# A change to a kernel

A Trainium2 kernel in Tile for eight cores. Each change is traced through the code before it is run; then its result is given, and at the end why.

## The inputs

From the reference program:

~~~python
kernel_name = 'mk_xattn_ffn_d2_seqx_r8_12bbb5'
~~~

The reference program's inputs, by name, type and shape, before any split over the cores:

~~~text
x: bfloat16 [4, 512, 128]
ctx_1024: bfloat16 [4, 32, 128]
L0_xattn_ln_m_g: bfloat16 [128]
L0_xattn_ln_m_b: bfloat16 [128]
L0_xattn_ln_l_g: bfloat16 [128]
L0_xattn_ln_l_b: bfloat16 [128]
L0_xattn_Wq: bfloat16 [128, 1024]
L0_xattn_Wkv: bfloat16 [128, 2048]
L0_xattn_Wout: bfloat16 [1024, 128]
L0_ffn_router_w: bfloat16 [128, 8]
L0_ffn_router_b: bfloat16 [8]
L0_ffn_w1: bfloat16 [8, 128, 1024]
L0_ffn_w2: bfloat16 [8, 512, 128]
L1_xattn_w_q: bfloat16 [128, 128]
L1_xattn_w_kv: bfloat16 [128, 16]
L1_xattn_w_concat: bfloat16 [128, 128]
L1_ffn_Wr: bfloat16 [128, 8]
L1_ffn_Wg: bfloat16 [8, 128, 256]
L1_ffn_Wu: bfloat16 [8, 128, 256]
L1_ffn_Wd: bfloat16 [8, 256, 128]
~~~

## The kernel

This version passes the check below.

~~~python
import concourse.bass as bass
import concourse.tile as tile
from concourse import mybir
F32 = mybir.dt.float32
F16 = mybir.dt.float16
BF16 = mybir.dt.bfloat16
ALU = mybir.AluOpType
ACTF = mybir.ActivationFunctionType
AX = mybir.AxisListType
PSUM = bass.MemoryType.PSUM
EPS = 1e-5
H = 16
def input_shard_spec():
    return {
        "x": (("core_a", "core_b"), None, None),
        "ctx_1024": (("core_a", "core_b"), None, None),
    }
def bc(ap, axis, shape):
    return ap.unsqueeze(axis).to_broadcast(shape)
def kernel(tc, ins, outs):
    nc = tc.nc
    V, S, G, T = nc.vector, nc.scalar, nc.gpsimd, nc.tensor
    x, ctx = ins["x"], ins["ctx_1024"]
    out = outs[0]
    with tc.tile_pool(name="w", bufs=1) as wp, \
         tc.tile_pool(name="act", bufs=1) as ap_, \
         tc.tile_pool(name="wk", bufs=2) as wk, \
         tc.tile_pool(name="ps", bufs=1, space=PSUM) as ps_:
        def pst(tag, dt=F32, n=None):
            n = n or (1024 if tag == "s" else 512)
            return ps_.tile([128, n], dt, name="ps_" + tag, tag=tag, bufs={"s": 2, "m": 2, "f": 1, "y": 1}[tag])
        xb = ap_.tile([128, 4, 128], BF16, name="xb")
        nc.sync.dma_start(out=xb[:].rearrange("p (h j) d -> p h j d", h=2),
                          in_=x[0].rearrange("(h p j) d -> p h j d", h=2, j=2))
        gbr = [wp.tile([2, 128], BF16, name="gbr%d" % i) for i in range(2)]
        gbn = ["ln_l_g", "ln_l_b", "ln_m_g", "ln_m_b"]
        wq = wp.tile([128, 1024], BF16, name="wq")
        wkv = wp.tile([128, 2048], BF16, name="wkv")
        cb = ap_.tile([32, 128], BF16, name="cb")
        def ld_gb(eng, i):
            eng.dma_start(out=gbr[i // 2][i % 2:i % 2 + 1, :], in_=ins["L0_xattn_" + gbn[i]][:].unsqueeze(0))
        ld_gb(nc.scalar, 0)
        ld_gb(nc.scalar, 1)
        nc.scalar.dma_start(out=wkv[:, 0:1024], in_=ins["L0_xattn_Wkv"][:, 0:1024])
        nc.sync.dma_start(out=wq[:], in_=ins["L0_xattn_Wq"][:, :])
        ld_gb(nc.sync, 2)
        ld_gb(nc.sync, 3)
        nc.sync.dma_start(out=cb[:], in_=ctx[0])
        nc.sync.dma_start(out=wkv[:, 1024:2048], in_=ins["L0_xattn_Wkv"][:, 1024:2048])
        wo = wp.tile([128, 8, 128], BF16, name="wo")
        nc.sync.dma_start(out=wo[:], in_=ins["L0_xattn_Wout"].rearrange("(c p) d -> p c d", p=128))
        par = nc.sync.partition_id() % 2
        xob = ap_.tile([128, 2, 128], BF16, name="xob")
        nc.sync.dma_start(out=xob[:], in_=x[0, bass.ds(par * 256, 256), :].rearrange("(p j) d -> p j d", j=2))
        l1kv = wp.tile([128, 16], BF16, name="l1kv")
        nc.sync.dma_start(out=l1kv[:], in_=ins["L1_xattn_w_kv"][:, :])
        l1q = wp.tile([128, 128], BF16, name="l1q")
        nc.sync.dma_start(out=l1q[:], in_=ins["L1_xattn_w_q"][:, :])
        l1o = wp.tile([128, 128], BF16, name="l1o")
        nc.sync.dma_start(out=l1o[:], in_=ins["L1_xattn_w_concat"][:, :])
        rw0 = wp.tile([128, 8], BF16, name="rw0")
        nc.sync.dma_start(out=rw0[:], in_=ins["L0_ffn_router_w"][:, :])
        rb0 = wp.tile([128, 8], BF16, name="rb0")
        nc.sync.dma_start(out=rb0[:], in_=ins["L0_ffn_router_b"][:].partition_broadcast(128))
        w1 = wp.tile([128, 8, 2, 128, 4], BF16, name="w1")
        for e in range(0, 8, 2):
            nc.sync.dma_start(out=w1[:, e:e + 2].rearrange("p e t q c -> p e (t q c)"),
                              in_=ins["L0_ffn_w1"][e:e + 2].rearrange("e p f -> p e f"))
        w2 = wp.tile([128, 8, 4, 128], BF16, name="w2")
        for e in range(0, 8, 4):
            nc.sync.dma_start(out=w2[:, e:e + 4].rearrange("p e c d -> p e (c d)"),
                              in_=ins["L0_ffn_w2"][e:e + 4].rearrange("e (p c) d -> p e (c d)", c=4))
        rwf = wp.tile([128, 2, 8], F32, name="rwf")
        rw1 = wp.tile([128, 8], BF16, name="rw1")
        nc.sync.dma_start(out=rw1[:], in_=ins["L1_ffn_Wr"][:, :])
        wg = wp.tile([128, 8, 128, 2], BF16, name="wg")
        nc.sync.dma_start(out=wg[:].rearrange("p e q c -> p e (q c)"), in_=ins["L1_ffn_Wg"].rearrange("e p f -> p e f"))
        wu = wp.tile([128, 8, 128, 2], BF16, name="wu")
        nc.sync.dma_start(out=wu[:].rearrange("p e q c -> p e (q c)"), in_=ins["L1_ffn_Wu"].rearrange("e p f -> p e f"))
        wd = wp.tile([128, 8, 2, 128], BF16, name="wd")
        nc.sync.dma_start(out=wd[:].rearrange("p e c d -> p e (c d)"),
                          in_=ins["L1_ffn_Wd"].rearrange("e (p c) d -> p e (c d)", c=2))
        warm = wp.tile([128, 512], F16, name="warm")
        V.memset(warm[:], 0.0)
        act0 = wp.tile([128, 1], F32, name="act0")
        S.activation(out=act0[:], in_=warm[:, 0:1], func=ACTF.Exp)
        idf = wp.tile([128, 128], F32, name="idf")
        G.memset(idf[:], 0.0)
        mhalf = wp.tile([128, 4], F32, name="mhalf")
        G.memset(mhalf[:], -0.5)
        G.affine_select(out=idf[:], in_=idf[:], compare_op=ALU.not_equal, fill=1.0, base=0,
                        pattern=[[-1, 128]], channel_multiplier=1)
        pwm = pst("f")
        def dummy(k, n=512):
            for i in range(k):
                T.matmul(pwm[:, 0:n], lhsT=warm[:, 0:128], rhs=warm[:, 0:n], start=True, stop=True)
        idb = wp.tile([128, 128], BF16, name="idb")
        qT = ap_.tile([128, 8, 256], F16, name="qT")
        kc = ap_.tile([128, 8, 4, 32], F16, name="kc")
        vx = ap_.tile([128, 4, 16, 65], F16, name="vx")
        vc = ap_.tile([128, 2, 2, 4, 65], F16, name="vc")
        def ln_stats(src, P, n, eps, name, mul=None):
            st = wk.tile([P, n, 6], F32, name="st" + name)
            mv = wk.tile([P, n, 2], F32, name="mv" + name)
            for i in range(n):
                V.bn_stats(st[:, i, :], src[:, i, :])
            for i in range(n):
                V.bn_aggr(mv[:, i, :], st[:, i, :])
            rs = wk.tile([P, n], F32, name="rs" + name)
            ve = wk.tile([P, n], F32, name="ve" + name)
            if mul is None:
                V.tensor_scalar(ve[:], mv[:, :, 1], eps, None, op0=ALU.add)
            else:
                V.tensor_scalar(ve[:], mv[:, :, 1], eps, mul, op0=ALU.add, op1=ALU.mult)
            G.tensor_tensor(out=rs[:], in0=ve[:], in1=mhalf[0:P, 0:n], op=ALU.pow)
            return mv, rs
        def ln_apply(dst, src, mv, rs, i):
            V.tensor_scalar(dst, src, mv[:, i, 0:1], rs[:, i:i + 1], op0=ALU.subtract, op1=ALU.mult)
        gbf = wp.tile([128, 4], F32, name="gbf")
        latT = ap_.tile([128, 512], F16, name="latT")
        def gb_cols(i):
            pgb = pst("m")
            T.matmul(pgb[:, 0:2], lhsT=gbr[i][:], rhs=idb[0:2, 0:2], start=True, stop=True)
            V.tensor_copy(gbf[:, 2 * i:2 * i + 2], pgb[:, 0:2])
        def latents():
            stx = []
            dummy(8)
            for h in range(2):
                stx.append(ln_stats(xb[:, 2 * h:2 * h + 2], 128, 2, EPS * EPS / (1.0 + EPS), "x%d" % h, 1.0 + EPS))
            V.tensor_copy(idb[:], idf[:])
            gb_cols(0)
            dummy(2)
            for h in range(2):
                pt = pst("s")
                for j in range(2):
                    zt = wk.tile([128, 128], F32, name="zt", bufs=4)
                    ln_apply(zt[:], xb[:, 2 * h + j, :], stx[h][0], stx[h][1], j)
                    T.transpose(pt[:, j * 128:(j + 1) * 128], zt[:], idf[:])
                dummy(1 + h)
                S.activation(out=latT[:, h * 256:(h + 1) * 256], in_=pt[:, 0:256], func=ACTF.Identity, scale=gbf[:, 0:1], bias=gbf[:, 1:2])
        parT = nc.tensor.partition_id() % 2
        kT = ap_.tile([128, 8, 512], F16, name="kT")
        qrhs = latT[:, bass.ds(parT * 256, 256)]
        vcp, scp = V.tensor_copy, S.copy
        ytag = [0]
        early = [True]
        def yf():
            ytag[0] += 1
            return pst(("fymm" if early[0] else "fy")[ytag[0] % (4 if early[0] else 2)])
        def q_proj(pp, ev):
            pq = yf()
            pqv = pq[:, 0:512].rearrange("p (i q) -> p i q", i=2)
            for i in range(2):
                p = 2 * pp + i
                T.matmul(pqv[:, i, :], lhsT=wq[:, p * 128:(p + 1) * 128], rhs=qrhs, start=True, stop=True)
            ev(qT[:, 2 * pp:2 * pp + 2, :], pqv)
        def k_proj(p, ev):
            pk = yf()
            T.matmul(pk[:], lhsT=wkv[:, p * 128:(p + 1) * 128], rhs=latT[:], start=True, stop=True)
            ev(kT[:, p, :], pk[:])
        def v_proj(i, hf, ev):
            pv = yf()
            T.matmul(pv[:], lhsT=latT[:, i * 128:(i + 1) * 128],
                     rhs=wkv[:, 1024 + hf * 512:1024 + (hf + 1) * 512], start=True, stop=True)
            ev(vx[:, i, 8 * hf:8 * hf + 8, 0:64], pv[:].rearrange("p (h d) -> p h d", d=64))
        idh = wp.tile([128, 128], F16, name="idh")
        msk = wp.tile([128, 4], F32, name="msk")
        ctxT = ap_.tile([128, 4, 32], F16, name="ctxT")
        def ctx_ln():
            V.tensor_copy(idh[:], idf[:])
            V.reduce_sum(out=msk[:], in_=idf[:].rearrange("p (r j) -> p r j", j=32), axis=AX.X)
            mvc, rsc = ln_stats(cb[:].unsqueeze(1), 32, 1, EPS, "c")
            zc = wk.tile([32, 128], F32, name="zc")
            return zc, mvc, rsc
        cl = []
        def ctx_z():
            zc, mvc, rsc = cl
            ln_apply(zc[:], cb[:], mvc, rsc, 0)
            gb_cols(1)
        def ctx_T():
            ptc = pst("m")
            T.transpose(ptc[:, 0:32], cl[0][:], idf[0:32, 0:32])
            V.tensor_scalar(ctxT[:], bc(ptc[:, 0:32], 1, [128, 4, 32]), gbf[:, 2:3], gbf[:, 3:4], op0=ALU.mult, op1=ALU.add)
        def ctx_k():
            pkc = pst("m")
            pkcv = pkc[:, 0:256].rearrange("p (c k) -> p c k", c=8)
            for p in range(8):
                T.matmul(pkcv[:, p, :], lhsT=wkv[:, p * 128:(p + 1) * 128], rhs=ctxT[:, 0, :], start=True, stop=True)
            for sl in range(4):
                V.tensor_copy(kc[:, sl:8:4, sl, :], pkcv[:, sl:8:4, :])
        def ctx_v(hf):
            if hf == 0:
                G.tensor_copy(vc[:, :, :, :, 64].rearrange("p a b r -> p (a b) r"), bc(msk[:], 1, [128, 4, 4]))
            pvc = pst("m")
            T.matmul(pvc[:], lhsT=ctxT[:].rearrange("p r k -> p (r k)"),
                     rhs=wkv[:, 1024 + hf * 512:1024 + (hf + 1) * 512], start=True, stop=True)
            pvcv = pvc[:].rearrange("p (s b d) -> p s b d", s=4, b=2)
            for b in range(2):
                V.tensor_tensor(out=vc[:, hf, b, :, 0:64], in0=pvcv[:, :, b, :], in1=bc(msk[:], 2, [128, 4, 64]), op=ALU.mult)
        mine = ap_.tile([128, 2, 128], BF16, name="mine")
        every = ap_.tile([128, 8, 256], BF16, name="every")
        rall = ap_.tile([128, 2, 16], F32, name="rall")
        rall1 = ap_.tile([128, 2, 16], F32, name="rall1")
        on = [ap_.tile([128, 16, 64], F16, name="on%d" % t) for t in range(2)]
        oT = [ap_.tile([128, 8, 128], F16, name="oT%d" % t) for t in range(2)]
        def scores(t, g, i, pt_):
            q0 = t * 128
            p = 2 * g + i
            ps = pst("s")
            psv = ps[:].rearrange("p (h k q) -> p h k q", h=2, k=4)
            for kt in range(4):
                for h in range(2):
                    r = slice(64 * h, 64 * h + 64)
                    T.matmul(psv[:, h, kt, :], lhsT=kT[r, p, kt * 128:(kt + 1) * 128], rhs=qT[r, p, q0:q0 + 128], start=True, stop=True)
            S.activation(out=pt_[:, 2 * i:2 * i + 2], in_=psv, func=ACTF.Exp, scale=0.125)
        def scores_c(t, gg):
            q0 = t * 128
            px = pst("s")[:].rearrange("p (h c q) -> p h c q", h=2, q=128)[:, :, 0, :]
            for i in range(4):
                p = 4 * gg + i
                for h in range(2):
                    r = slice(64 * h, 64 * h + 64)
                    T.matmul(px[:, h], lhsT=kc[r, p].rearrange("p s k -> p (s k)"), rhs=qT[r, p, q0:q0 + 128], start=(i == 0), stop=(i == 3))
            ptc_ = wk.tile([128, 2, 128], F16, name="ptc_", bufs=4)
            S.activation(out=ptc_[:], in_=px, func=ACTF.Exp, scale=0.125)
            return ptc_
        def pv(t, g, pt_, ptc_):
            po = pst("m")
            for i in range(4):
                for kt in range(4):
                    T.matmul(po[:, i * 65:(i + 1) * 65], lhsT=pt_[:, i, kt, :], rhs=vx[:, kt, 4 * g + i, :],
                             start=(kt == 0 and i == 0), stop=False, skip_group_check=True)
            for b in range(2):
                T.matmul(po[:, 0:260].rearrange("p (i b d) -> p i b d", i=2, b=2)[:, :, b, :], lhsT=ptc_[:, b, :],
                         rhs=vc[:, g // 2, b, 2 * (g % 2):2 * (g % 2) + 2, :], start=False, stop=(b == 1), skip_group_check=True)
            pov = po[:, 0:260].rearrange("p (i d) -> p i d", d=65)
            rc = rall[:, t, 4 * g:4 * g + 4]
            V.reciprocal(rc, pov[:, :, 64])
            V.tensor_tensor(out=on[t][:, 4 * g:4 * g + 4, :], in0=pov[:, :, 0:64], in1=bc(rc, 2, [128, 4, 64]), op=ALU.mult)
        def o_tr(t, g):
            pT = pst("m", F16, 1024)
            for i in range(2):
                T.transpose(pT[:, i * 128:(i + 1) * 128], on[t][:, 4 * g + 2 * i:4 * g + 2 * i + 2, :].rearrange("p h d -> p (h d)"), idh[:])
            V.tensor_copy(oT[t][:, 2 * g:2 * g + 2, :], pT[:, 0:256].rearrange("p (i q) -> p i q", i=2))
        def w_out(t):
            pacc = pst("m")
            for c in range(8):
                T.matmul(pacc[:, 0:128], lhsT=oT[t][:, c, :], rhs=wo[:, c, :], start=(c == 0), stop=(c == 7))
            x1 = wk.tile([128, 128], F32, name="x1")
            V.tensor_tensor(out=x1[:], in0=pacc[:, 0:128], in1=xob[:, t, :], op=ALU.add)
            return x1
        m1 = ap_.tile([128, 512], F16, name="m1")
        vw = ap_.tile([128, 4, 9], F16, name="vw")
        blk = ap_.tile([128, 16, 32], F16, name="blk")
        hmask = wp.tile([128, 16], F32, name="hmask")
        rctxT = ap_.tile([128, 4, 32], BF16, name="rctxT")
        def l1_ctx():
            V.reduce_sum(out=hmask[:], in_=idf[:].rearrange("p (h j) -> p h j", j=8), axis=AX.X)
            ptc2 = pst("m", BF16, 1024)
            T.transpose(ptc2[:, 0:32], cb[:], idb[0:32, 0:32])
            V.tensor_copy(rctxT[:], bc(ptc2[:, 0:32], 1, [128, 4, 32]))
        def l1_kv():
            G.tensor_copy(rwf[:, 0, :], rw0[:])
            pl = pst("m")
            kvr = ap_.tile([128, 16, 8], BF16, name="kvr")
            G.tensor_copy(kvr[:], bc(l1kv[:, 0:8], 1, [128, 16, 8]))
            T.matmul(pl[:, 0:32], lhsT=kvr[:].rearrange("p h j -> p (h j)"), rhs=rctxT[:, 0, :], start=True, stop=True)
            T.matmul(pl[:, 32:40], lhsT=rctxT[:].rearrange("p r k -> p (r k)"), rhs=l1kv[:, 8:16], start=True, stop=True)
            kv1 = ap_.tile([128, 40], F16, name="kv1")
            V.tensor_copy(kv1[:], pl[:, 0:40])
            G.tensor_copy(vw[:, :, 8], msk[:])
            G.tensor_tensor(out=vw[:, :, 0:8], in0=bc(kv1[:, 32:40], 1, [128, 4, 8]), in1=bc(msk[:], 2, [128, 4, 8]), op=ALU.mult)
            G.tensor_tensor(out=blk[:], in0=bc(kv1[:, 0:32], 1, [128, 16, 32]), in1=bc(hmask[:], 2, [128, 16, 32]), op=ALU.mult)
            pw = pst("m", BF16, 1024)
            T.transpose(pw[:, 0:128], l1q[:], idb[:])
            V.tensor_copy(l1qT[:], pw[:, 0:128])
        l1qT = ap_.tile([128, 128], BF16, name="l1qT")
        def l1_m1():
            G.tensor_copy(rwf[:, 1, :], rw1[:])
            pm = pst("f")
            T.matmul(pm[:], lhsT=l1qT[:], rhs=blk[:].rearrange("p h k -> p (h k)"), start=True, stop=True)
            V.tensor_copy(m1[:], pm[:])
        SM = ("f", "m")
        YT = ("y", "m")
        def norm_z(src):
            mv, rs = ln_stats(src[:].unsqueeze(1), 128, 1, EPS, "n")
            z = wk.tile([128, 128], F32, name="z")
            ln_apply(z[:], src[:], mv, rs, 0)
            return z
        def norm_T(z, pt):
            pz = pst(pt)
            T.transpose(pz[:, 0:128], z[:], idf[:])
            zf = wk.tile([128, 128], F32, name="zf")
            S.copy(zf[:], pz[:, 0:128])
            zT = wk.tile([128, 128], F16, name="zT")
            S.copy(zT[:], pz[:, 0:128])
            return zT, zf
        def router(zf, i, pt):
            pr = pst(pt)
            T.matmul(pr[:, 0:8], lhsT=zf[:], rhs=rwf[:, i, :], start=True, stop=True)
            return pr
        def expert_bcast(w, zT, xe, pbs):
            wb = wk.tile([128, 4, 128], F16, name="wb")
            for hf in range(2):
                pbv = pbs[hf]().rearrange("p (e q) -> p e q", e=4)
                for e in range(4):
                    T.matmul(pbv[:, e], lhsT=w[:, 4 * hf + e:4 * hf + e + 1].to_broadcast([128, 128]), rhs=idh[:], start=True, stop=True)
                if hf == 0:
                    V.tensor_tensor(out=xe[:, 0:4, :], in0=pbv, in1=bc(zT[:], 1, [128, 4, 128]), op=ALU.mult)
                else:
                    S.copy(wb[:], pbv)
                    V.tensor_tensor(out=xe[:, 4:8, :], in0=wb[:], in1=bc(zT[:], 1, [128, 4, 128]), op=ALU.mult)
        def ffn0(t, res):
            x1 = res["x1"]
            pt, yt = SM[t], YT[t]
            z = norm_z(x1)
            yield
            zT, zf = norm_T(z, pt)
            yield
            pr = router(zf, 0, pt)
            lg = wk.tile([128, 8], F32, name="lg")
            V.tensor_tensor(out=lg[:], in0=pr[:, 0:8], in1=rb0[:], op=ALU.add)
            m8 = wk.tile([128, 8], F32, name="m8")
            V.max(out=m8[:], in_=lg[:])
            oh = wk.tile([128, 8], F16, name="oh")
            V.tensor_scalar(oh[:], lg[:], m8[:, 0:1], None, op0=ALU.is_equal)
            yield
            xe = wk.tile([128, 8, 128], F16, name="xe")
            if t == 0:
                pbs = [lambda: pst("y")[:], lambda: pst("f")[:]]
            else:
                pb = pst("s")
                pbs = [lambda: pb[:, 0:512], lambda: pb[:, 512:1024]]
            expert_bcast(oh, zT, xe, pbs)
            yield
            nm = wk.tile([128, 1], F32, name="nm")
            G.tensor_scalar(nm[:], m8[:, 0:1], -1.0, 1.0, op0=ALU.mult, op1=ALU.mult)
            pe = wk.tile([128, 8], F32, name="pe")
            se = wk.tile([128, 1], F32, name="se")
            S.activation(out=pe[:], in_=lg[:], func=ACTF.Exp, bias=nm[:], accum_out=se[:])
            mp = wk.tile([128, 1], F32, name="mp")
            V.reciprocal(mp[:], se[:])
            mph = wk.tile([128, 1], F32, name="mph")
            G.tensor_scalar(mph[:], mp[:], 0.5, 1.0, op0=ALU.mult, op1=ALU.mult)
            ohf = wk.tile([128, 8], F32, name="ohf")
            G.tensor_copy(ohf[:], oh[:])
            hT = wk.tile([128, 4, 128], F16, name="hT")
            if t == 1:
                pas = pst("s")
            for c0, n in ((0, 2), (2, 1), (3, 1)):
                if t == 0:
                    pa = pst("f")[:]
                else:
                    pa = pas[:, 0:512] if c0 == 0 else pas[:, 512:1024]
                    if c0 == 3:
                        pa = pst("m")[:]
                w = n * 128
                for hf in range(2):
                    for c in range(n):
                        o = hf * w + c * 128
                        for e in range(8):
                            T.matmul(pa[:, o:o + 128], lhsT=w1[:, e, hf, :, c0 + c], rhs=xe[:, e, :], start=(e == 0), stop=(e == 7))
                th = wk.tile([128, 256], F32, name="th")
                S.activation(out=th[:, 0:w], in_=pa[:, 0:w], func=ACTF.Tanh, scale=0.5)
                sa = wk.tile([128, 256], F32, name="sa")
                V.scalar_tensor_tensor(out=sa[:, 0:w], in0=th[:, 0:w], scalar=1.0, in1=pa[:, 0:w], op0=ALU.add, op1=ALU.mult)
                V.tensor_tensor(out=hT[:, c0:c0 + n, :].rearrange("p c q -> p (c q)"), in0=sa[:, 0:w], in1=pa[:, w:2 * w], op=ALU.mult)
                if t == 1:
                    if c0 == 0:
                        pys_ = pst("s")
                        py = [pys_[:, 0:512], pys_[:, 512:1024]]
                    for c in range(c0, c0 + n):
                        for hf in range(2):
                            T.matmul(py[hf], lhsT=hT[:, c, :], rhs=w2[:, 4 * hf:4 * hf + 4, c, :], start=(c == 0), stop=(c == 3))
                yield
            ym = wk.tile([128, 8, 128], F16, name="ym")
            for hf in range(2):
                if t == 0:
                    pyh = pst("y")[:]
                    for c in range(4):
                        T.matmul(pyh, lhsT=hT[:, c, :], rhs=w2[:, 4 * hf:4 * hf + 4, c, :], start=(c == 0), stop=(c == 3))
                else:
                    pyh = py[hf]
                if hf == 0:
                    V.tensor_tensor(out=ym[:, 0:4, :], in0=pyh.rearrange("p (e d) -> p e d", e=4), in1=bc(ohf[:, 0:4], 2, [128, 4, 128]), op=ALU.mult)
                else:
                    for e in range(4):
                        S.activation(out=ym[:, 4 + e, :], in_=pyh[:, e * 128:(e + 1) * 128], func=ACTF.Copy, scale=ohf[:, 4 + e:5 + e])
            pys = pst(pt)
            for e in range(8):
                T.matmul(pys[:, 0:128], lhsT=idh[:], rhs=ym[:, e, :], start=(e == 0), stop=(e == 7))
            x2 = wk.tile([128, 128], F32, name="x2")
            V.scalar_tensor_tensor(out=x2[:], in0=pys[:, 0:128], scalar=mph[:], in1=x1[:], op0=ALU.mult, op1=ALU.add)
            res["x2"] = x2
            yield
        def xattn1(t, res):
            x2 = res["x2"]
            pt, yt = SM[t], YT[t]
            mv, rs = ln_stats(x2[:].unsqueeze(1), 128, 1, EPS, "n")
            xc = wk.tile([128, 128], F32, name="z")
            V.tensor_scalar(xc[:], x2[:], mv[:, 0, 0:1], None, op0=ALU.subtract)
            rsc_ = wk.tile([128, 1], F32, name="rsc_")
            G.tensor_scalar(rsc_[:], rs[:], 8.0 ** -0.5, 1.0, op0=ALU.mult, op1=ALU.mult)
            pz = pst(pt)
            T.transpose(pz[:, 0:128], xc[:], idf[:])
            zT = wk.tile([128, 128], F16, name="zT")
            S.copy(zT[:], pz[:, 0:128])
            yield
            ps = pst(pt)
            T.matmul(ps[:], lhsT=zT[:], rhs=m1[:], start=True, stop=True)
            pe = wk.tile([128, 512], BF16, name="pe1")
            pnT = wk.tile([128, 4, 128], BF16, name="pnT")
            pT = pst(yt, BF16, 1024)
            for q in range(2):
                S.activation(out=pe[:, 256 * q:256 * q + 256], in_=ps[:, 256 * q:256 * q + 256], func=ACTF.Exp, scale=rsc_[:])
                for i in range(2 * q, 2 * q + 2):
                    T.transpose(pT[:, i * 128:(i + 1) * 128], pe[:, 128 * i:128 * i + 128], idb[:])
                V.tensor_copy(pnT[:, 2 * q:2 * q + 2], pT[:, 256 * q:256 * q + 256].rearrange("p (i q) -> p i q", i=2))
            yield
            po = pst(yt)
            for i in range(4):
                T.matmul(po[:, 36 * i:36 * i + 36], lhsT=pnT[:, i, :], rhs=vw[:].rearrange("p r d -> p (r d)"), start=True, stop=True)
            pov = po[:, 0:144].rearrange("p (h d) -> p h d", d=9)
            V.reciprocal(rall1[:, t, :], pov[:, :, 8])
            o1 = wk.tile([128, 16, 8], F16, name="o1")
            V.tensor_tensor(out=o1[:], in0=pov[:, :, 0:8], in1=bc(rall1[:, t, :], 2, [128, 16, 8]), op=ALU.mult)
            pT2 = pst(yt, F16, 1024)
            T.transpose(pT2[:, 0:128], o1[:].rearrange("p h d -> p (h d)"), idh[:])
            o1T = wk.tile([128, 128], F16, name="o1T")
            S.copy(o1T[:], pT2[:, 0:128])
            px = pst(yt)
            T.matmul(px[:, 0:128], lhsT=o1T[:], rhs=l1o[:], start=True, stop=True)
            x3 = wk.tile([128, 128], F32, name="x3")
            V.tensor_tensor(out=x3[:], in0=px[:, 0:128], in1=x2[:], op=ALU.add)
            res["x3"] = x3
            yield
        def ffn1(t, res):
            x3 = res["x3"]
            pt, yt = SM[t], YT[t]
            z = norm_z(x3)
            yield
            zT, zf = norm_T(z, pt)
            yield
            sg = wk.tile([128, 8, 256], F16, name="sg")
            def mm4(pa, w, rhs, e):
                for i in range(2):
                    for c in range(2):
                        o = (2 * i + c) * 128
                        T.matmul(pa[:, o:o + 128], lhsT=w[:, e + i, :, c], rhs=rhs(e + i), start=True, stop=True)
            def gate(pa, e):
                mm4(pa, wg, lambda _: zT[:], e)
                so = sg[:, e:e + 2, :].rearrange("p e q -> p (e q)")
                if t == 1:
                    S.activation(out=so, in_=pa, func=ACTF.Silu)
                else:
                    th = wk.tile([128, 512], F32, name="th1")
                    S.activation(out=th[:], in_=pa, func=ACTF.Tanh, scale=0.5)
                    V.scalar_tensor_tensor(out=so, in0=th[:], scalar=1.0, in1=pa, op0=ALU.add, op1=ALU.mult)
            def bank(i):
                if t == 0:
                    return pst("fm"[i % 2])[:]
                if i % 2 == 0:
                    sb[0] = pst("s")
                return sb[0][:, 512 * (i % 2):512 * (i % 2) + 512]
            sb = [None]
            pr = router(zf, 1, pt)
            gate(bank(0), 0)
            lg = wk.tile([128, 8], F32, name="lg")
            V.tensor_copy(lg[:], pr[:, 0:8])
            m8 = wk.tile([128, 8], F32, name="m8")
            V.max(out=m8[:], in_=lg[:])
            df = wk.tile([128, 1], F32, name="df")
            V.tensor_tensor(out=df[:], in0=m8[:, 0:1], in1=m8[:, 1:2], op=ALU.subtract)
            td = wk.tile([128, 1], F32, name="td")
            S.activation(out=td[:], in_=df[:], func=ACTF.Tanh, scale=0.5)
            cs = 0.5 if t == 1 else 0.25
            wab = wk.tile([128, 2], F32, name="wab")
            G.tensor_scalar(wab[:, 0:1], td[:], cs, cs, op0=ALU.mult, op1=ALU.add)
            G.tensor_scalar(wab[:, 1:2], td[:], -cs, cs, op0=ALU.mult, op1=ALU.add)
            e2 = wk.tile([128, 8], F32, name="e2")
            V.tensor_scalar(e2[:], lg[:], m8[:, 1:2], wab[:, 1:2], op0=ALU.is_equal, op1=ALU.mult)
            e1 = wk.tile([128, 8], F32, name="e1")
            V.tensor_scalar(e1[:], lg[:], m8[:, 0:1], wab[:, 0:1], op0=ALU.is_equal, op1=ALU.mult)
            we = wk.tile([128, 8], F16, name="we1")
            G.tensor_tensor(out=we[:], in0=e1[:], in1=e2[:], op=ALU.add)
            xe = wk.tile([128, 8, 128], F16, name="xe")
            for i in range(1, 4):
                gate(bank(i), 2 * i)
            yield
            expert_bcast(we, zT, xe, [lambda: pst(pt)[:], lambda: pst(YT[t])[:]])
            yield
            po = pst(YT[t])
            for i in range(4):
                pu = bank(i)
                mm4(pu, wu, lambda e: xe[:, e, :], 2 * i)
                hh = wk.tile([128, 4, 128], F16, name="hh1", bufs=3)
                V.tensor_tensor(out=hh[:].rearrange("p c q -> p (c q)"), in0=sg[:, 2 * i:2 * i + 2, :].rearrange("p e q -> p (e q)"), in1=pu, op=ALU.mult)
                for j in range(4):
                    e, c = 2 * i + j // 2, j % 2
                    T.matmul(po[:, 0:128], lhsT=hh[:, j, :], rhs=wd[:, e, c, :], start=(e == 0 and c == 0), stop=(e == 7 and c == 1))
                yield
            V.tensor_tensor(out=mine[:, t, :], in0=po[:, 0:128], in1=x3[:], op=ALU.add)
            yield
        def run(gen, n=99):
            for _ in range(n):
                if next(gen, 1) is not None:
                    return
        R = [{}, {}]
        seq = [(t, g) for t in range(2) for g in range(4)]
        P, C = {}, {}
        def pvn(n):
            t, g = seq[n]
            pv(t, g, P[n], C[t, g // 2])
        def otr(n):
            o_tr(*seq[n])
        def sc(t, gg):
            C[t, gg] = scores_c(t, gg)
        def wout(t):
            R[t]["x1"] = w_out(t)
        L = lambda f, *a: (lambda: f(*a))
        def late():
            early[0] = False
        def late():
            early[0] = False
        ch = []
        def chain(t):
            yield from ffn0(t, R[t])
            yield from xattn1(t, R[t])
            yield from ffn1(t, R[t])
        def go(n=1):
            if not ch:
                ch.append(chain(0))
            for _ in range(n):
                next(ch[0], None)
        fills = {
            (0, 0): [L(k_proj, 2, vcp), L(k_proj, 3, scp)],
            (0, 1): [L(ctx_z), L(v_proj, 0, 0, vcp), L(v_proj, 1, 0, scp)],
            (1, 0): [L(v_proj, 2, 0, vcp), L(v_proj, 3, 0, scp), L(q_proj, 2, vcp)],
            (1, 1): [L(ctx_T), L(k_proj, 4, vcp), L(k_proj, 5, scp)],
            (2, 0): [L(ctx_k), L(q_proj, 3, vcp)],
            (2, 1): [L(k_proj, 6, vcp), L(k_proj, 7, scp), L(late), L(ctx_v, 0)],
            (3, 0): [L(v_proj, 0, 1, vcp), L(sc, 0, 0)],
            (3, 1): [L(v_proj, 1, 1, scp), L(pvn, 0), L(v_proj, 2, 1, vcp)],
            (4, 0): [L(pvn, 1), L(otr, 0), L(v_proj, 3, 1, scp), L(sc, 0, 1)],
            (4, 1): [L(ctx_v, 1), L(otr, 1), L(pvn, 2)],
            (5, 0): [L(pvn, 3), L(otr, 2)],
            (5, 1): [L(l1_kv), L(otr, 3), L(wout, 0)],
            (6, 0): [L(go), L(sc, 1, 0)],
            (6, 1): [L(pvn, 4), L(go)],
            (7, 0): [L(pvn, 5), L(otr, 4), L(go), L(sc, 1, 1)],
            (7, 1): [L(otr, 5), L(go)],
        }
        EN = mybir.EngineType
        with tc.manual_schedule(engines={EN.PE, EN.Activation, EN.DVE, EN.Pool}):
            latents()
            cl.extend(ctx_ln())
            l1_ctx()
            G.memset(kc[:], 0.0)
            G.memset(vx[:, :, :, 64:65], 1.0)
            q_proj(0, vcp)
            k_proj(0, scp)
            k_proj(1, scp)
            q_proj(1, vcp)
            for n, (t, g) in enumerate(seq):
                P[n] = wk.tile([128, 4, 4, 128], F16, name="pt_", bufs=8)
                for i in range(2):
                    scores(t, g, i, P[n])
                    for f in fills[n, i]:
                        f()
            pvn(6)
            go()
            otr(6)
            pvn(7)
            go()
            l1_m1()
            otr(7)
            wout(1)
        ch = ch[0]
        c0, c1 = ch, chain(1)
        done = [False, False]
        for _ in range(40):
            for c in (c1, c0):
                next(c, None)
        with tc.collective(replica_groups=[list(range(8))], shared_outs=[every[:]], sems=1) as cc:
            (recv,) = cc.sems
            cc.remote_dma_broadcast_einops(every[:], mine[:].rearrange("p j d -> p (j d)"), remote_sem=recv, repeat="R p f -> S p R f")
            cc.wait_inc(recv, 16, acquire=[every[:]])
        ov = out.rearrange("b s d -> (b s) d").rearrange("(r p j) d -> p r (j d)", r=8, j=2)
        nc.sync.dma_start(out=ov, in_=every[:])
~~~

## The check

Each version is built for the chip and then run in the instruction-level simulator with its race detector on. The run must end, and the outputs must be finite and agree with the reference within bounds. A version can fail by a data race, a semaphore race, a deadlock, NaN or inf, wrong values, a read of memory that it has not written, or a refusal by the build. The simulator fills memory that was never written with NaN and refuses most reads of bytes that still belong to an earlier tile. Tile gives a tile its slot at its first write; tiles of one tag take their slots in the order in which the code first writes them, while other ready work may be reordered; a deadlock over slots is found when the kernel is built.

## Change 1, to the kernel above

~~~diff
--- before.py
+++ after.py
@@ -26,9 +26,11 @@
          tc.tile_pool(name="act", bufs=1) as ap_, \
          tc.tile_pool(name="wk", bufs=2) as wk, \
          tc.tile_pool(name="ps", bufs=1, space=PSUM) as ps_:
+        pools = {}
+        BUFS = {"m": 2, "f": 1, "y": 1, "s": 2, "a": 3, "w": 1}
         def pst(tag, dt=F32, n=None):
             n = n or (1024 if tag == "s" else 512)
-            return ps_.tile([128, n], dt, name="ps_" + tag, tag=tag, bufs={"s": 2, "m": 2, "f": 1, "y": 1}[tag])
+            return pools.get(tag, ps_).tile([128, n], dt, name="ps_" + tag, tag=tag, bufs=BUFS[tag])
         xb = ap_.tile([128, 4, 128], BF16, name="xb")
         nc.sync.dma_start(out=xb[:].rearrange("p (h j) d -> p h j d", h=2),
                           in_=x[0].rearrange("(h p j) d -> p h j d", h=2, j=2))
@@ -276,12 +278,12 @@
             V.tensor_copy(l1qT[:], pw[:, 0:128])
         l1qT = ap_.tile([128, 128], BF16, name="l1qT")
         def l1_m1():
-            G.tensor_copy(rwf[:, 1, :], rw1[:])
             pm = pst("f")
             T.matmul(pm[:], lhsT=l1qT[:], rhs=blk[:].rearrange("p h k -> p (h k)"), start=True, stop=True)
             V.tensor_copy(m1[:], pm[:])
         SM = ("f", "m")
         YT = ("y", "m")
+        AT = ("f", "a")
         def norm_z(src):
             mv, rs = ln_stats(src[:].unsqueeze(1), 128, 1, EPS, "n")
             z = wk.tile([128, 128], F32, name="z")
@@ -299,20 +301,9 @@
             pr = pst(pt)
             T.matmul(pr[:, 0:8], lhsT=zf[:], rhs=rwf[:, i, :], start=True, stop=True)
             return pr
-        def expert_bcast(w, zT, xe, pbs):
-            wb = wk.tile([128, 4, 128], F16, name="wb")
-            for hf in range(2):
-                pbv = pbs[hf]().rearrange("p (e q) -> p e q", e=4)
-                for e in range(4):
-                    T.matmul(pbv[:, e], lhsT=w[:, 4 * hf + e:4 * hf + e + 1].to_broadcast([128, 128]), rhs=idh[:], start=True, stop=True)
-                if hf == 0:
-                    V.tensor_tensor(out=xe[:, 0:4, :], in0=pbv, in1=bc(zT[:], 1, [128, 4, 128]), op=ALU.mult)
-                else:
-                    S.copy(wb[:], pbv)
-                    V.tensor_tensor(out=xe[:, 4:8, :], in0=wb[:], in1=bc(zT[:], 1, [128, 4, 128]), op=ALU.mult)
         def ffn0(t, res):
             x1 = res["x1"]
-            pt, yt = SM[t], YT[t]
+            pt, yt, at = SM[t], YT[t], AT[t]
             z = norm_z(x1)
             yield
             zT, zf = norm_T(z, pt)
@@ -326,13 +317,16 @@
             V.tensor_scalar(oh[:], lg[:], m8[:, 0:1], None, op0=ALU.is_equal)
             yield
             xe = wk.tile([128, 8, 128], F16, name="xe")
-            if t == 0:
-                pbs = [lambda: pst("y")[:], lambda: pst("f")[:]]
-            else:
-                pb = pst("s")
-                pbs = [lambda: pb[:, 0:512], lambda: pb[:, 512:1024]]
-            expert_bcast(oh, zT, xe, pbs)
-            yield
+            wb = wk.tile([128, 4, 128], F16, name="wb")
+            for hf in range(2):
+                pbv = pst((at, yt)[hf] if t == 0 else at)[:].rearrange("p (e q) -> p e q", e=4)
+                for e in range(4):
+                    T.matmul(pbv[:, e], lhsT=oh[:, 4 * hf + e:4 * hf + e + 1].to_broadcast([128, 128]), rhs=idh[:], start=True, stop=True)
+                if hf == 0:
+                    V.tensor_tensor(out=xe[:, 0:4, :], in0=pbv, in1=bc(zT[:], 1, [128, 4, 128]), op=ALU.mult)
+                else:
+                    S.copy(wb[:], pbv)
+                    V.tensor_tensor(out=xe[:, 4:8, :], in0=wb[:], in1=bc(zT[:], 1, [128, 4, 128]), op=ALU.mult)
             nm = wk.tile([128, 1], F32, name="nm")
             G.tensor_scalar(nm[:], m8[:, 0:1], -1.0, 1.0, op0=ALU.mult, op1=ALU.mult)
             pe = wk.tile([128, 8], F32, name="pe")
@@ -345,54 +339,50 @@
             ohf = wk.tile([128, 8], F32, name="ohf")
             G.tensor_copy(ohf[:], oh[:])
             hT = wk.tile([128, 4, 128], F16, name="hT")
-            if t == 1:
-                pas = pst("s")
+            yield
             for c0, n in ((0, 2), (2, 1), (3, 1)):
-                if t == 0:
-                    pa = pst("f")[:]
-                else:
-                    pa = pas[:, 0:512] if c0 == 0 else pas[:, 512:1024]
-                    if c0 == 3:
-                        pa = pst("m")[:]
+                pa = pst(at)[:]
                 w = n * 128
-                for hf in range(2):
-                    for c in range(n):
+                for c in range(n):
+                    for hf in range(2):
                         o = hf * w + c * 128
                         for e in range(8):
                             T.matmul(pa[:, o:o + 128], lhsT=w1[:, e, hf, :, c0 + c], rhs=xe[:, e, :], start=(e == 0), stop=(e == 7))
+                    if n == 2 and c == 0:
+                        yield
                 th = wk.tile([128, 256], F32, name="th")
                 S.activation(out=th[:, 0:w], in_=pa[:, 0:w], func=ACTF.Tanh, scale=0.5)
                 sa = wk.tile([128, 256], F32, name="sa")
                 V.scalar_tensor_tensor(out=sa[:, 0:w], in0=th[:, 0:w], scalar=1.0, in1=pa[:, 0:w], op0=ALU.add, op1=ALU.mult)
                 V.tensor_tensor(out=hT[:, c0:c0 + n, :].rearrange("p c q -> p (c q)"), in0=sa[:, 0:w], in1=pa[:, w:2 * w], op=ALU.mult)
-                if t == 1:
-                    if c0 == 0:
-                        pys_ = pst("s")
-                        py = [pys_[:, 0:512], pys_[:, 512:1024]]
-                    for c in range(c0, c0 + n):
-                        for hf in range(2):
-                            T.matmul(py[hf], lhsT=hT[:, c, :], rhs=w2[:, 4 * hf:4 * hf + 4, c, :], start=(c == 0), stop=(c == 3))
                 yield
             ym = wk.tile([128, 8, 128], F16, name="ym")
-            for hf in range(2):
+            py = [None, None]
+            for s in range(2):
                 if t == 0:
-                    pyh = pst("y")[:]
-                    for c in range(4):
-                        T.matmul(pyh, lhsT=hT[:, c, :], rhs=w2[:, 4 * hf:4 * hf + 4, c, :], start=(c == 0), stop=(c == 3))
+                    todo = [(s, c) for c in range(4)]
+                    py[s] = pst(yt)
                 else:
-                    pyh = py[hf]
-                if hf == 0:
-                    V.tensor_tensor(out=ym[:, 0:4, :], in0=pyh.rearrange("p (e d) -> p e d", e=4), in1=bc(ohf[:, 0:4], 2, [128, 4, 128]), op=ALU.mult)
-                else:
+                    todo = [(hf, c) for c in (2 * s, 2 * s + 1) for hf in range(2)]
+                    if s == 0:
+                        py = [pst(yt), pst(yt)]
+                for hf, c in todo:
+                    T.matmul(py[hf][:], lhsT=hT[:, c, :], rhs=w2[:, 4 * hf:4 * hf + 4, c, :], start=(c == 0), stop=(c == 3))
+                if t == 0 and s == 0 or t == 1 and s == 1:
+                    V.tensor_tensor(out=ym[:, 0:4, :], in0=py[0][:].rearrange("p (e d) -> p e d", e=4), in1=bc(ohf[:, 0:4], 2, [128, 4, 128]), op=ALU.mult)
+                if s == 1:
                     for e in range(4):
-                        S.activation(out=ym[:, 4 + e, :], in_=pyh[:, e * 128:(e + 1) * 128], func=ACTF.Copy, scale=ohf[:, 4 + e:5 + e])
-            pys = pst(pt)
+                        if e == 0:
+                            V.tensor_scalar(ym[:, 4 + e, :], py[1][:, e * 128:(e + 1) * 128], ohf[:, 4 + e:5 + e], None, op0=ALU.mult)
+                        else:
+                            S.activation(out=ym[:, 4 + e, :], in_=py[1][:, e * 128:(e + 1) * 128], func=ACTF.Copy, scale=ohf[:, 4 + e:5 + e])
+                yield
+            pys = pst(at)
             for e in range(8):
                 T.matmul(pys[:, 0:128], lhsT=idh[:], rhs=ym[:, e, :], start=(e == 0), stop=(e == 7))
             x2 = wk.tile([128, 128], F32, name="x2")
             V.scalar_tensor_tensor(out=x2[:], in0=pys[:, 0:128], scalar=mph[:], in1=x1[:], op0=ALU.mult, op1=ALU.add)
             res["x2"] = x2
-            yield
         def xattn1(t, res):
             x2 = res["x2"]
             pt, yt = SM[t], YT[t]
@@ -401,6 +391,7 @@
             V.tensor_scalar(xc[:], x2[:], mv[:, 0, 0:1], None, op0=ALU.subtract)
             rsc_ = wk.tile([128, 1], F32, name="rsc_")
             G.tensor_scalar(rsc_[:], rs[:], 8.0 ** -0.5, 1.0, op0=ALU.mult, op1=ALU.mult)
+            yield
             pz = pst(pt)
             T.transpose(pz[:, 0:128], xc[:], idf[:])
             zT = wk.tile([128, 128], F16, name="zT")
@@ -409,13 +400,18 @@
             ps = pst(pt)
             T.matmul(ps[:], lhsT=zT[:], rhs=m1[:], start=True, stop=True)
             pe = wk.tile([128, 512], BF16, name="pe1")
+            for q in range(2):
+                S.activation(out=pe[:, 256 * q:256 * q + 256], in_=ps[:, 256 * q:256 * q + 256], func=ACTF.Exp, scale=rsc_[:])
+            if t == 1:
+                pre = wk.tile([128, 1], F32, name="pre")
+                S.activation(out=pre[:], in_=pe[:, 0:1], func=ACTF.Silu)
+            yield
             pnT = wk.tile([128, 4, 128], BF16, name="pnT")
             pT = pst(yt, BF16, 1024)
             for q in range(2):
-                S.activation(out=pe[:, 256 * q:256 * q + 256], in_=ps[:, 256 * q:256 * q + 256], func=ACTF.Exp, scale=rsc_[:])
                 for i in range(2 * q, 2 * q + 2):
                     T.transpose(pT[:, i * 128:(i + 1) * 128], pe[:, 128 * i:128 * i + 128], idb[:])
-                V.tensor_copy(pnT[:, 2 * q:2 * q + 2], pT[:, 256 * q:256 * q + 256].rearrange("p (i q) -> p i q", i=2))
+                (S.copy if q and t else V.tensor_copy)(pnT[:, 2 * q:2 * q + 2], pT[:, 256 * q:256 * q + 256].rearrange("p (i q) -> p i q", i=2))
             yield
             po = pst(yt)
             for i in range(4):
@@ -424,16 +420,17 @@
             V.reciprocal(rall1[:, t, :], pov[:, :, 8])
             o1 = wk.tile([128, 16, 8], F16, name="o1")
             V.tensor_tensor(out=o1[:], in0=pov[:, :, 0:8], in1=bc(rall1[:, t, :], 2, [128, 16, 8]), op=ALU.mult)
+            yield
             pT2 = pst(yt, F16, 1024)
             T.transpose(pT2[:, 0:128], o1[:].rearrange("p h d -> p (h d)"), idh[:])
             o1T = wk.tile([128, 128], F16, name="o1T")
             S.copy(o1T[:], pT2[:, 0:128])
+            yield
             px = pst(yt)
             T.matmul(px[:, 0:128], lhsT=o1T[:], rhs=l1o[:], start=True, stop=True)
             x3 = wk.tile([128, 128], F32, name="x3")
             V.tensor_tensor(out=x3[:], in0=px[:, 0:128], in1=x2[:], op=ALU.add)
             res["x3"] = x3
-            yield
         def ffn1(t, res):
             x3 = res["x3"]
             pt, yt = SM[t], YT[t]
@@ -441,30 +438,27 @@
             yield
             zT, zf = norm_T(z, pt)
             yield
-            sg = wk.tile([128, 8, 256], F16, name="sg")
-            def mm4(pa, w, rhs, e):
-                for i in range(2):
-                    for c in range(2):
-                        o = (2 * i + c) * 128
-                        T.matmul(pa[:, o:o + 128], lhsT=w[:, e + i, :, c], rhs=rhs(e + i), start=True, stop=True)
-            def gate(pa, e):
-                mm4(pa, wg, lambda _: zT[:], e)
-                so = sg[:, e:e + 2, :].rearrange("p e q -> p (e q)")
+            hs = []
+            def gate_up(e):
+                pp = [pst("a"), pst("a")]
+                for pa, w in zip(pp, (wg, wu)):
+                    for i in range(2):
+                        for c in range(2):
+                            o = (2 * i + c) * 128
+                            T.matmul(pa[:, o:o + 128], lhsT=w[:, e + i, :, c], rhs=zT[:], start=True, stop=True)
+                sg = wk.tile([128, 512], F16, name="sg")
                 if t == 1:
-                    S.activation(out=so, in_=pa, func=ACTF.Silu)
+                    S.activation(out=sg[:], in_=pp[0][:], func=ACTF.Silu)
                 else:
                     th = wk.tile([128, 512], F32, name="th1")
-                    S.activation(out=th[:], in_=pa, func=ACTF.Tanh, scale=0.5)
-                    V.scalar_tensor_tensor(out=so, in0=th[:], scalar=1.0, in1=pa, op0=ALU.add, op1=ALU.mult)
-            def bank(i):
-                if t == 0:
-                    return pst("fm"[i % 2])[:]
-                if i % 2 == 0:
-                    sb[0] = pst("s")
-                return sb[0][:, 512 * (i % 2):512 * (i % 2) + 512]
-            sb = [None]
-            pr = router(zf, 1, pt)
-            gate(bank(0), 0)
+                    S.activation(out=th[:], in_=pp[0][:], func=ACTF.Tanh, scale=0.5)
+                    V.scalar_tensor_tensor(out=sg[:], in0=th[:], scalar=1.0, in1=pp[0][:], op0=ALU.add, op1=ALU.mult)
+                hh = wk.tile([128, 4, 128], F16, name="hh1", bufs=4)
+                V.tensor_tensor(out=hh[:].rearrange("p c q -> p (c q)"), in0=sg[:], in1=pp[1][:], op=ALU.mult)
+                hs.append(hh)
+            gate_up(0)
+            yield
+            pr = router(zf, 1, "w")
             lg = wk.tile([128, 8], F32, name="lg")
             V.tensor_copy(lg[:], pr[:, 0:8])
             m8 = wk.tile([128, 8], F32, name="m8")
@@ -481,25 +475,45 @@
             V.tensor_scalar(e2[:], lg[:], m8[:, 1:2], wab[:, 1:2], op0=ALU.is_equal, op1=ALU.mult)
             e1 = wk.tile([128, 8], F32, name="e1")
             V.tensor_scalar(e1[:], lg[:], m8[:, 0:1], wab[:, 0:1], op0=ALU.is_equal, op1=ALU.mult)
-            we = wk.tile([128, 8], F16, name="we1")
+            we = wk.tile([128, 8], F32, name="we1")
             G.tensor_tensor(out=we[:], in0=e1[:], in1=e2[:], op=ALU.add)
-            xe = wk.tile([128, 8, 128], F16, name="xe")
-            for i in range(1, 4):
-                gate(bank(i), 2 * i)
-            yield
-            expert_bcast(we, zT, xe, [lambda: pst(pt)[:], lambda: pst(YT[t])[:]])
-            yield
-            po = pst(YT[t])
-            for i in range(4):
-                pu = bank(i)
-                mm4(pu, wu, lambda e: xe[:, e, :], 2 * i)
-                hh = wk.tile([128, 4, 128], F16, name="hh1", bufs=3)
-                V.tensor_tensor(out=hh[:].rearrange("p c q -> p (c q)"), in0=sg[:, 2 * i:2 * i + 2, :].rearrange("p e q -> p (e q)"), in1=pu, op=ALU.mult)
+            yield
+            acc = x3
+            ym = wk.tile([128, 4, 128], F16, name="ym1")
+            pys = pst(pt)
+            py = [None, None]
+            def down(i):
+                nonlocal acc
+                if t == 0 or i % 2 == 0:
+                    py[i // 2] = pst(yt)
                 for j in range(4):
                     e, c = 2 * i + j // 2, j % 2
-                    T.matmul(po[:, 0:128], lhsT=hh[:, j, :], rhs=wd[:, e, c, :], start=(e == 0 and c == 0), stop=(e == 7 and c == 1))
-                yield
-            V.tensor_tensor(out=mine[:, t, :], in0=po[:, 0:128], in1=x3[:], op=ALU.add)
+                    o = (e % (2 if t == 0 else 4)) * 128
+                    T.matmul(py[i // 2][:, o:o + 128], lhsT=hs[i][:, j, :], rhs=wd[:, e, c, :], start=(c == 0), stop=(c == 1))
+                o = (2 * i % (2 if t == 0 else 4)) * 128
+                nacc = wk.tile([128, 128], F32, name="acc%d" % (i % 2))
+                V.scalar_tensor_tensor(out=nacc[:], in0=py[i // 2][:, o:o + 128], scalar=we[:, 2 * i:2 * i + 1], in1=acc[:], op0=ALU.mult, op1=ALU.add)
+                acc = nacc
+                S.activation(out=ym[:, i, :], in_=py[i // 2][:, o + 128:o + 256], func=ACTF.Copy, scale=we[:, 2 * i + 1:2 * i + 2])
+            def fold(i):
+                T.matmul(pys[:, 0:128], lhsT=idh[:], rhs=ym[:, i, :], start=(i == 0), stop=(i == 3))
+            gate_up(2)
+            yield
+            down(0)
+            gate_up(4)
+            yield
+            down(1)
+            fold(0)
+            gate_up(6)
+            yield
+            down(2)
+            fold(1)
+            yield
+            down(3)
+            fold(2)
+            yield
+            fold(3)
+            V.tensor_tensor(out=mine[:, t, :], in0=pys[:, 0:128], in1=acc[:], op=ALU.add)
             yield
         def run(gen, n=99):
             for _ in range(n):
@@ -532,55 +546,67 @@
                 ch.append(chain(0))
             for _ in range(n):
                 next(ch[0], None)
+        def chain1():
+            ch.append(chain(1))
+            next(ch[1], None)
+        def merge(order):
+            for c in order.split():
+                if c[0] == "d":
+                    dummy(int(c[1:]), 128)
+                else:
+                    next(ch[int(c)], None)
         fills = {
             (0, 0): [L(k_proj, 2, vcp), L(k_proj, 3, scp)],
             (0, 1): [L(ctx_z), L(v_proj, 0, 0, vcp), L(v_proj, 1, 0, scp)],
             (1, 0): [L(v_proj, 2, 0, vcp), L(v_proj, 3, 0, scp), L(q_proj, 2, vcp)],
-            (1, 1): [L(ctx_T), L(k_proj, 4, vcp), L(k_proj, 5, scp)],
-            (2, 0): [L(ctx_k), L(q_proj, 3, vcp)],
+            (1, 1): [L(k_proj, 4, vcp), L(k_proj, 5, vcp), L(ctx_T)],
+            (2, 0): [L(q_proj, 3, vcp), L(ctx_k), L(l1_kv)],
             (2, 1): [L(k_proj, 6, vcp), L(k_proj, 7, scp), L(late), L(ctx_v, 0)],
             (3, 0): [L(v_proj, 0, 1, vcp), L(sc, 0, 0)],
-            (3, 1): [L(v_proj, 1, 1, scp), L(pvn, 0), L(v_proj, 2, 1, vcp)],
-            (4, 0): [L(pvn, 1), L(otr, 0), L(v_proj, 3, 1, scp), L(sc, 0, 1)],
-            (4, 1): [L(ctx_v, 1), L(otr, 1), L(pvn, 2)],
-            (5, 0): [L(pvn, 3), L(otr, 2)],
-            (5, 1): [L(l1_kv), L(otr, 3), L(wout, 0)],
-            (6, 0): [L(go), L(sc, 1, 0)],
-            (6, 1): [L(pvn, 4), L(go)],
+            (3, 1): [L(v_proj, 1, 1, vcp), L(pvn, 0), L(v_proj, 2, 1, vcp)],
+            (4, 0): [L(pvn, 1), L(v_proj, 3, 1, scp), L(sc, 0, 1)],
+            (4, 1): [L(otr, 0), L(ctx_v, 1), L(pvn, 2)],
+            (5, 0): [L(otr, 1), L(pvn, 3)],
+            (5, 1): [L(otr, 2), L(l1_m1)],
+            (6, 0): [L(otr, 3), L(sc, 1, 0)],
+            (6, 1): [L(wout, 0), L(go), L(pvn, 4)],
             (7, 0): [L(pvn, 5), L(otr, 4), L(go), L(sc, 1, 1)],
             (7, 1): [L(otr, 5), L(go)],
         }
         EN = mybir.EngineType
-        with tc.manual_schedule(engines={EN.PE, EN.Activation, EN.DVE, EN.Pool}):
-            latents()
-            cl.extend(ctx_ln())
-            l1_ctx()
-            G.memset(kc[:], 0.0)
-            G.memset(vx[:, :, :, 64:65], 1.0)
-            q_proj(0, vcp)
-            k_proj(0, scp)
-            k_proj(1, scp)
-            q_proj(1, vcp)
-            for n, (t, g) in enumerate(seq):
-                P[n] = wk.tile([128, 4, 4, 128], F16, name="pt_", bufs=8)
-                for i in range(2):
-                    scores(t, g, i, P[n])
-                    for f in fills[n, i]:
-                        f()
-            pvn(6)
-            go()
-            otr(6)
-            pvn(7)
-            go()
-            l1_m1()
-            otr(7)
-            wout(1)
-        ch = ch[0]
-        c0, c1 = ch, chain(1)
-        done = [False, False]
-        for _ in range(40):
-            for c in (c1, c0):
-                next(c, None)
+        with tc.tile_pool(name="psA", bufs=1, space=PSUM) as psa:
+            pools["s"] = psa
+            with tc.manual_schedule(engines={EN.PE, EN.Activation, EN.DVE, EN.Pool}):
+                latents()
+                cl.extend(ctx_ln())
+                l1_ctx()
+                G.memset(kc[:], 0.0)
+                G.memset(vx[:, :, :, 64:65], 1.0)
+                q_proj(0, vcp)
+                k_proj(0, scp)
+                k_proj(1, scp)
+                q_proj(1, vcp)
+                for n, (t, g) in enumerate(seq):
+                    P[n] = wk.tile([128, 4, 4, 128], F16, name="pt_", bufs=8)
+                    for i in range(2):
+                        scores(t, g, i, P[n])
+                        for f in fills[n, i]:
+                            f()
+        with tc.tile_pool(name="psB", bufs=1, space=PSUM) as psb:
+            pools["a"] = pools["w"] = psb
+            pwm = pst("w")
+            with tc.manual_schedule(engines={EN.PE}):
+                G.tensor_copy(rwf[:, 1, :], rw1[:])
+                pvn(6)
+                go()
+                otr(6)
+                pvn(7)
+                go()
+                otr(7)
+                go()
+                wout(1)
+                chain1()
+                merge("0 1 0 1 0 1 0 d6 1 0 1 0 1 0 1 0 1 0 1 0 d4 1 d4 0 1 0 0 1 0 1 0 1 0 1 0 d2 0 1 0 d4 1 d4 1 d4 1 1 1 1 1 1 1 1 1 1 0 0 0 0")
         with tc.collective(replica_groups=[list(range(8))], shared_outs=[every[:]], sems=1) as cc:
             (recv,) = cc.sems
             cc.remote_dma_broadcast_einops(every[:], mine[:].rearrange("p j d -> p (j d)"), remote_sem=recv, repeat="R p f -> S p R f")
~~~

### Trace

1. Hunks, in order.
- `pst` gets `pools` and `BUFS`, with new tags "a" (3) and "w" (1).
- `l1_m1` loses the copy into `rwf[:, 1, :]`; that copy moves to the start of the last block.
- `AT = ("f", "a")` is added.
- `expert_bcast` is removed and inlined in `ffn0`.
- `ffn0` uses `at` for `pa` and `pys` and has new yields; tag "s" goes.
- `xattn1` has new yields, a `Silu` preload into `pre`, and one PSUM copy that may run on ScalarE.
- `ffn1` becomes `gate_up`/`down`/`fold`; the weights `we` are applied after the down product; the router uses tag "w".
- `fills` is reordered; `chain1` and `merge` are new.
- Pools "psA" (tag "s") and "psB" (tags "a", "w") are opened one after the other. `pwm = pst("w")` rebinds the dummy target, and the second block is manual for PE only.

2. PSUM space. "ps" holds m 2 + f 1 + y 1 = 4 banks. "psA" holds two tiles of 1024 fp32, 2 × 4 KiB, which is 4 banks. "psB" holds a 3 + w 1 = 4 banks. "psB" opens after "psA" closes, so 8 banks are in use in either phase, matching the 8 banks of 2 KiB per partition that the Trainium skill's PSUM page gives.

3. Is any "s" tile used after "psA" closes? The users of "s" are `latents`, `scores` and `scores_c`. The last are `scores(1, 3, 1, ...)` at n = 7 and `L(sc, 1, 1)` in `(7, 0)`, both inside the block. `pvn(6)` and `pvn(7)` read SBUF tiles `pt_` and `ptc_`. No use remains.

4. Is any "a" or "w" tile requested before "psB" opens? Chain 0 is stepped by `L(go)` in `(6, 1)`, `(7, 0)` and `(7, 1)`: three segments, `norm_z`, `norm_T`, and router 0 with `pt` = "f". No "a" or "w" appears; with t = 0, `at` is "f". Chain 1 starts in `chain1()` inside "psB". Closed.

5. `rwf[:, 1, :]`: written by `G.tensor_copy(rwf[:, 1, :], rw1[:])` ahead of both `router(zf, 1, "w")` calls. `rwf[:, 0, :]` is written in `l1_kv`, now at `(2, 0)`, before the first router. `l1_m1` at `(5, 1)` reads `l1qT` and `blk`, both filled by `l1_kv`. These orders hold.

6. Segments of one chain, counted by yields. `ffn0`: norm 1, norm_T 2, router 3, broadcast 4, first half of c0 = 0 in 5, rest 6, c0 = 2 in 7, c0 = 3 in 8, s = 0 in 9, s = 1 in 10. Segment 11 runs the `x2` sum and the statistics of `xattn1`; 12 transpose; 13 exp; 14 `pnT`; 15 `o1`; 16 `o1T`; 17 `px` and `norm_z`; 18 `norm_T`; 19 `gate_up(0)`; 20 router on "w"; 21 `gate_up(2)`; 22 to 25 `down(0)` to `down(3)`; 26 `mine`.

7. Tag "w" has one slot. `pwm = pst("w")` is one tile, called once, and `dummy` writes `pwm[:, 0:n]` each time through the closure; it never asks for a new tile. `router(zf, 1, "w")` asks for a second tile of that tag. Does every dummy come before the first router on "w"?

8. Before `merge`, chain 0 has done 3 + 3 = 6 segments and chain 1 has done 1. Walking the order string:
- "0 1 0 1 0 1 0 d6": chain 0 at 10, chain 1 at 4, and `d6` first-writes `pwm`, taking the "w" slot.
- "1 0 1 0 1 0 1 0 1 0 1 0 d4": chain 0 at 16, chain 1 at 10.
- "1 d4 0 1 0 0 1 0": chain 1 at 11, dummies, chain 0 at 17, chain 1 at 12, chain 0 at 18 and 19, chain 1 at 13, then chain 0 at 20. This is `pr = router(zf, 1, "w")`.
- "1 0 1 0 1 0 d2": chain 0 reaches 23, chain 1 is at 16, and then `d2` writes `pwm` again.
- "0 1 0 d4 1 d4 1 d4": three more groups on `pwm`.

So 2 + 4 + 4 + 4 = 14 matmuls on the old "w" tile follow the first write of the new one.

9. Can the old tile be freed earlier? A tile's release depends on all its accessors, so `pwm` is held until the last `d4`. The router's matmul is the first write of the second "w" tile and needs the only slot. Both are PE instructions, and the block is `tc.manual_schedule(engines={EN.PE})`, which keeps PE in written order: router matmul first, the 14 dummies after. The router waits for the release, the release waits for dummies behind the router. That is a cycle, and nothing at run time can break it.

10. Could `pwm` still be the "f" tile for those dummies? `pwm = pst("w")` is an assignment in `kernel`, the scope whose variable `dummy` closes over, so all merge dummies go to "w". `BUFS` gives `"w": 1`, and `pools["w"]` is `psb`, with no second slot.

11. Other slots. Tag "a": chain 1's last use is `pys = pst(at)` in segment 11; chain 0's `gate_up(0)` in 19 comes after it in the walk, and `gate_up` takes two of three. Tag "m" for chain 1 in `ffn1`: `pys` takes one at `fold(0)`, and `py[0]` is read out in `down(1)` before `py[1]` is written in `down(2)`. Chain 0 holds "f" for `pys` to the end, but chain 1 uses "m" and "a" only. Tag "hh1" has 4 slots; chain 1's first comes after chain 0's `down(3)`. No second cycle appears.

12. Values. With t = 0, `cs` = 0.25 pairs with (tanh + 1) · gate, and `we` is applied per token after the down product, which is linear; `we` is now F32, as the scalar operand. The router takes `zf` in fp32. `V` and `S` read PSUM, `G` does not. No fault in the arithmetic shows.

13. Weighing: the only fault found is the single "w" slot, fixed by the written PE order and so certain on every schedule. It would be met when the kernel is built, before any value is computed. The forecast is a deadlock over slots, between `router(zf, 1, "w")` in chain 0 and the `d2` and `d4` dummies that follow it.

Verdict before the run: it deadlocks (chance of passing: 6 in 100).

### Result

The version deadlocked.

~~~text
concourse.bass_interp.DeadlockException: Deadlock detected!
Tile ps_w_1255 (needed by I-1256, InstMatmult from kernel.py::302) is waiting for a slot of tag 'w' of pool 'psB' (bufs=1); all of that tag's slots are held by ps_w_780.
If the tiles on a line above must be live at the same time, raise bufs= for their tag or give some of them another tag.
Core 0, ins I-1258, InstTensorCopy from kernel.py::463 deadlocked waiting for instruction I-1256, InstMatmult from kernel.py::302 to complete in instruction I-1258
Core 0, ins I-1260, InstMax from kernel.py::465 deadlocked waiting for instruction I-1258, InstTensorCopy from kernel.py::463 to complete in instruction I-1260
Core 0, ins I-1262, InstTensorTensor from kernel.py::467 deadlocked waiting for instruction I-1260, InstMax from kernel.py::465 to complete in instruction I-1262
Core 0, ins I-1264, InstActivation from kernel.py::469 deadlocked waiting for instruction I-1262, InstTensorTensor from kernel.py::467 to complete in instruction I-1264
Core 0, ins I-1266, InstTensorScalarPtr from kernel.py::472 deadlocked waiting for instruction I-1264, InstActivation from kernel.py::469 to complete in instruction I-1266
Core 0, ins I-1267, InstTensorScalarPtr from kernel.py::473 deadlocked waiting for instruction I-1264, InstActivation from kernel.py::469 to complete in instruction I-1267
Core 0, ins I-1269, InstTensorScalarPtr from kernel.py::475 deadlocked waiting for instruction I-1258, InstTensorCopy from kernel.py::463 to complete in instruction I-1269
Core 0, ins I-1269, InstTensorScalarPtr from kernel.py::475 deadlocked waiting for instruction I-1260, InstMax from kernel.py::465 to complete in instruction I-1269
Core 0, ins I-1269, InstTensorScalarPtr from kernel.py::475 deadlocked waiting for instruction I-1267, InstTensorScalarPtr from kernel.py::473 to complete in instruction I-1269
Core 0, ins I-1271, InstTensorScalarPtr from kernels/tile_ow
~~~

## Trying a fix

Steps 8 and 9 found this fault: `ps_w_780` is `pwm`, `ps_w_1255` is the `pr` of chain 0, and I-1256 is the router matmul. A repair needs a fresh "w" tile per dummy group; `bufs=2` would need a ninth PSUM bank.

~~~diff
--- before.py
+++ after.py
@@ -551,6 +551,8 @@
             next(ch[1], None)
         def merge(order):
+            nonlocal pwm
             for c in order.split():
                 if c[0] == "d":
+                    pwm = pst("w")
                     dummy(int(c[1:]), 128)
                 else:
@@ -595,5 +597,4 @@
         with tc.tile_pool(name="psB", bufs=1, space=PSUM) as psb:
             pools["a"] = pools["w"] = psb
-            pwm = pst("w")
             with tc.manual_schedule(engines={EN.PE}):
                 G.tensor_copy(rwf[:, 1, :], rw1[:])
~~~

Each dummy group now ends its own "w" tile before the next is written. `d2` waits only for the copy of `pr` into `lg`, which needs nothing later on PE. PSUM stays at 8 banks. A hidden wait remains: chain 1's last "acc1" write needs chain 0's `mine`, whose `fold(3)` comes last on PE. No chain 1 matmul reads that sum, and DVE may reorder, so it should resolve. Chance of passing: 83 in 100.

The patched version passed the check.

The run confirms that the patched version builds without a slot deadlock and passes the check; it was not run on a chip. The patch cures the fault and keeps every dummy group. It gives up some freedom: `d2`, for one, now waits for the DVE copy of `pr`. The forecast's "chain 1's last "acc1" write needs chain 0's `mine`" is false: chain 1's own first "acc1" tile is free once `down(2)` has read it. Its "A repair needs a fresh "w" tile per dummy group" is too strong: the groups before chain 0's router may share one tile, and `d2` and the three `d4` groups after it may share a second, since chain 1's router comes after them all. No other place needs mending.

## Why change 1 failed

The deciding rule is Tile's: a tile keeps its slot until all its accessors are done, and a second tile of a one-slot tag is first written only after that. The code adds the written PE order of `tc.manual_schedule(engines={EN.PE})`.

Before the change there was no `"w"` tag. The dummies wrote an `"f"` tile, all of them in `latents`, and `ffn1` called `router(zf, 1, pt)`.

On a chip. The build stops while the instructions are being ordered, so no program exists and nothing reaches a chip.

The trace in hindsight. Steps 7 to 9 decided it. Recounted: 26 segments, chain 0 at 6 before `merge`, router at 20, and 2 + 4 + 4 + 4 = 14 later dummies; all hold.

Step 11 has false words: "chain 1 uses "m" and "a" only". In `ffn1` chain 1 also asks for `"w"`, through the same `router(zf, 1, "w")`. This leaves the verdict alone, since chain 1's router comes after the last dummy and the point there was `"f"`. Step 11 is also false where it says of tag `"a"` that chain 1's last use is `pys = pst(at)` in segment 11: that is its last use in `ffn0`, and chain 1's `gate_up` asks for two `"a"` tiles in each of segments 19, 21, 22 and 23. In the walk these come after chain 0's last `gate_up`, in its segment 23, so the verdict stands.

The failing run settles that the slot cycle is found while building. It did not test the value or other-slot checks; the patched version, which leaves those lines as they were, passed them. No step rested on left-out lines.

To carry over. When a one-slot tag gains a second tile, list every access to the first tile, read or write, closures such as `dummy` included. Check that none of them stands after the second tile's first write in the written order of a manually scheduled engine, or waits for something that does.
